# A change to a kernel

A Trainium2 kernel in Tile for eight cores. Each change is traced through the code before it is run; then its result is given, and at the end why.

## The inputs

From the reference program:

~~~python
kernel_name = 'mk_flamingo_gated_d1_seqx_r2_3557a7'
~~~

The reference program's inputs, by name, type and shape, before any split over the cores:

~~~text
x: bfloat16 [16, 512, 512]
ctx_1024: bfloat16 [16, 512, 512]
g_xattn: bfloat16 [1]
g_ffn: bfloat16 [1]
L0_xattn_Wq: bfloat16 [512, 1024]
L0_xattn_Wk: bfloat16 [512, 1024]
L0_xattn_Wv: bfloat16 [512, 1024]
L0_xattn_Wo: bfloat16 [1024, 512]
L0_ffn_W_r: bfloat16 [512, 512]
L0_ffn_W_k: bfloat16 [512, 512]
L0_ffn_W_v: bfloat16 [512, 512]
L0_ffn_mu_r: bfloat16 [512]
L0_ffn_mu_k: bfloat16 [512]
~~~

## The kernel

This version passes the check below.

~~~python
from concourse import mybir
import concourse.bass as bass
from concourse.libnrt import PhysicalAddress, get_dma_mask_from_physical, logical_to_physical_core_id
F32 = mybir.dt.float32
BF = mybir.dt.bfloat16
I32 = mybir.dt.int32
AF = mybir.ActivationFunctionType
ALU = mybir.AluOpType
B = 2
S = 512
D = 512
H = 16
NP = 8
VW = 66
EPS = 1e-5
CLAMP = 60.0
def input_shard_spec():
    ax = ("core_a", "core_b", "hbm")
    return {"x": (ax, None, None), "ctx_1024": (ax, None, None)}
def kernel(tc, ins, outs):
    nc = tc.nc
    out = outs[0]
    x_d, c_d = ins["x"], ins["ctx_1024"]
    groups = [list(range(8))]
    with (
        tc.sbuf_pool(name="const", bufs=1) as cst,
        tc.sbuf_pool(name="work", bufs=2) as wk,
        tc.sbuf_pool(name="recv", bufs=1) as rp,
        tc.psum_pool(name="ps_s", bufs=2) as ps_s,
        tc.psum_pool(name="ps_m", bufs=2) as ps_m,
        tc.psum_pool(name="ps_o", bufs=1) as ps_o,
        tc.psum_pool(name="ps_t", bufs=1) as ps_t,
    ):
        x_sb = [cst.tile([128, 4, D], BF, name=f"x{b}") for b in range(B)]
        c_sb = [wk.tile([128, 4, D], BF, name="raw", bufs=3) for b in range(B)]
        wq = cst.tile([128, 4, 1024], BF, name="wq")
        wk_ = cst.tile([128, 4, 1024], BF, name="wk_")
        wv = cst.tile([128, 4, 1024], BF, name="wv")
        wo = cst.tile([128, 8, D], BF, name="wo")
        wfrT = cst.tile([128, 4, D], BF, name="wfrT")
        wfkT = cst.tile([128, 4, D], BF, name="wfkT")
        wfvT = cst.tile([128, 4, D], BF, name="wfvT")
        def load_act(dst, src, b, lo=0, hi=4):
            nc.sync.dma_start(out=dst[:, lo:hi, :],
                              in_=src[b].rearrange("(t p) d -> p t d", p=128)[:, lo:hi, :])
        def load_w(dst, name, lo=None, hi=None):
            src = ins[name].rearrange("(c p) n -> p c n", p=128)
            if lo is None:
                nc.sync.dma_start(out=dst[:], in_=src)
            else:
                nc.sync.dma_start(out=dst[:, :, lo:hi], in_=src[:, :, lo:hi])
        load_act(c_sb[0], c_d, 0, 0, 2)
        load_act(c_sb[0], c_d, 0, 2, 4)
        load_act(x_sb[0], x_d, 0)
        load_w(wk_, "L0_xattn_Wk", 0, 512)
        load_w(wq, "L0_xattn_Wq", 0, 512)
        load_w(wv, "L0_xattn_Wv", 0, 512)
        load_w(wk_, "L0_xattn_Wk", 512, 1024)
        load_w(wq, "L0_xattn_Wq", 512, 1024)
        load_w(wv, "L0_xattn_Wv", 512, 1024)
        mu = cst.tile([128, 2, 4], BF, name="mu")
        g_raw = cst.tile([128, 2], BF, name="g_raw")
        wfk = wk.tile([128, 4, D], BF, name="raw", bufs=3)
        load_w(wfk, "L0_ffn_W_k")
        load_act(c_sb[1], c_d, 1)
        load_act(x_sb[1], x_d, 1)
        load_w(wo, "L0_xattn_Wo")
        nc.sync.dma_start(out=mu[:, 0, :], in_=ins["L0_ffn_mu_r"].rearrange("(c p) -> p c", p=128))
        nc.sync.dma_start(out=mu[:, 1, :], in_=ins["L0_ffn_mu_k"].rearrange("(c p) -> p c", p=128))
        nc.sync.dma_start(out=g_raw[:, 0:1], in_=ins["g_xattn"][:].partition_broadcast(128))
        nc.sync.dma_start(out=g_raw[:, 1:2], in_=ins["g_ffn"][:].partition_broadcast(128))
        wfr = wk.tile([128, 4, D], BF, name="raw", bufs=3)
        load_w(wfr, "L0_ffn_W_r")
        wfv = wk.tile([128, 4, D], BF, name="raw", bufs=3)
        load_w(wfv, "L0_ffn_W_v")
        ident = cst.tile([128, 128], BF, name="ident")
        nc.gpsimd.memset(ident[:], 1.0)
        nc.gpsimd.affine_select(ident[:], ident[:], [[-1, 128]], ALU.is_equal, 0.0,
                                base=0, channel_multiplier=1)
        vaug = [cst.tile([128, 4, H, VW], BF, name=f"vaug{b}") for b in range(B)]
        nc.gpsimd.memset(vaug[0][:, :, :, 64:66], 1.0)
        band = cst.tile([128, 2, 384], BF, name="band")
        nc.gpsimd.memset(band[:], 8.0 * CLAMP)
        for lo, sgn in ((0, -1), (256, 1)):
            blk = band[:, :, lo:lo + 128]
            nc.gpsimd.affine_select(blk, blk, [[0, 2], [sgn, 128]], ALU.is_ge, -16384.0,
                                    base=0, channel_multiplier=-sgn)
        nc.gpsimd.memset(vaug[1][:, :, :, 64:66], 1.0)
        every = [rp.tile([128, 7, D], BF, name=f"every{i}") for i in range(4)]
        for e in every:
            nc.gpsimd.memset(e[:].rearrange("p r d -> p (r d)").bitcast(F32), 0.0)
        muf = cst.tile([128, 2, 4], F32, name="muf")
        mub = cst.tile([128, 4, 128], BF, name="mub")
        gt = cst.tile([128, 2], F32, name="gt")
        rcs = cst.tile([128, 32, 4], F32, name="rcs")
        def small_consts():
            nc.vector.tensor_copy(muf[:], mu[:])
            nc.gpsimd.tensor_copy(mub[:], mu[:, 1, :].unsqueeze(2).to_broadcast([128, 4, 128]))
            nc.scalar.activation(gt[:], g_raw[:], AF.Tanh)
            nc.vector.tensor_scalar(gt[:, 1:2], gt[:, 1:2], 0.5, None, ALU.mult)
        def rstd_of(var, n):
            v = wk.tile([128, n], F32, name=f"nv{n}")
            nc.vector.tensor_scalar(v[:], var, EPS, None, ALU.add)
            y = wk.tile([128, n], F32, name=f"ny{n}", bufs=4)
            yi = y[:].bitcast(I32)
            nc.vector.tensor_scalar(yi, v[:].bitcast(I32), 1, None, ALU.logical_shift_right)
            nc.vector.tensor_scalar(yi, yi, -1.0, float(0x5F3759DF), ALU.mult, ALU.add)
            q = wk.tile([128, n], F32, name=f"nq{n}")
            for _ in range(2):
                if n == 1:
                    nc.vector.scalar_tensor_tensor(q[:], y[:], y[:], v[:], ALU.mult, ALU.mult)
                else:
                    nc.vector.tensor_tensor(q[:], y[:], y[:], ALU.mult)
                    nc.vector.tensor_tensor(q[:], q[:], v[:], ALU.mult)
                nc.vector.tensor_scalar(q[:], q[:], -0.5, 1.5, ALU.mult, ALU.add)
                nc.vector.tensor_tensor(y[:], y[:], q[:], ALU.mult)
            return y
        def transpose_block(dst, src, on_act=False):
            pt = ps_t.tile([128, 1024], BF, name="pt")
            for c in range(4):
                nc.tensor.transpose(pt[:, c * 128:(c + 1) * 128], src[:, c * 128:(c + 1) * 128], ident[:])
            res = pt[:, 0:512].rearrange("p (c t) -> p c t", c=4)
            if on_act:
                nc.scalar.activation(dst, res, AF.Copy)
            else:
                nc.vector.tensor_copy(dst, res)
        def stats(mv, src):
            st = wk.tile([128, 6], F32, name="st")
            nc.vector.bn_stats(st[:], src)
            nc.vector.bn_aggr(mv, st[:])
        cT = [None] * B
        xnT = [None] * B
        def prep_c(b, ts, on_act):
            if cT[b] is None:
                cT[b] = wk.tile([128, 4, S], BF, name="cT")
            for t in ts:
                transpose_block(cT[b][:, :, t * 128:(t + 1) * 128], c_sb[b][:, t, :], on_act)
        mv4 = {}
        def prep_x_stats(b):
            mv = wk.tile([128, 4, 2], F32, name="mv4")
            for t in range(4):
                stats(mv[:, t, :], x_sb[b][:, t, :])
            mv4[b] = (mv, rstd_of(mv[:, :, 1], 4))
        def prep_x(b, ts):
            if xnT[b] is None:
                xnT[b] = wk.tile([128, 4, S], BF, name="xnT")
            mv, rs = mv4[b]
            for t in ts:
                xn = wk.tile([128, D], BF, name="xn", bufs=2)
                nc.vector.tensor_scalar(xn[:], x_sb[b][:, t, :], mv[:, t, 0:1], rs[:, t:t + 1],
                                        ALU.subtract, ALU.mult)
                transpose_block(xnT[b][:, :, t * 128:(t + 1) * 128], xn[:], on_act=t % 2 == 1)
        def transpose_weight(raw, dst):
            for t in range(4):
                transpose_block(dst[:, :, t * 128:(t + 1) * 128], raw[:, t, :], on_act=t % 2 == 1)
        def proj_v(b, t, n):
            pm = ps_m.tile([128, 512], F32, name="pm")
            for c in range(4):
                nc.tensor.matmul(pm[:], lhsT=cT[b][:, c, t * 128:(t + 1) * 128],
                                 rhs=wv[:, c, n * 512:(n + 1) * 512], start=c == 0, stop=c == 3)
            nc.scalar.activation(vaug[b][:, t, n * 8:(n + 1) * 8, 0:64],
                                 pm[:].rearrange("p (h d) -> p h d", h=8), AF.Copy)
        kT, qT = {}, {}
        def proj(dst, nm, w, src, b, p):
            pm = ps_m.tile([128, 512], F32, name="pm")
            for c in range(4):
                nc.tensor.matmul(pm[:], lhsT=w[:, c, p * 128:(p + 1) * 128], rhs=src[b][:, c, :],
                                 start=c == 0, stop=c == 3)
            t = wk.tile([128, S], BF, name=nm, bufs=12)
            nc.scalar.activation(t[:], pm[:], AF.Copy)
            dst[b, p] = t
        def proj_k(b, p):
            proj(kT, "kT", wk_, cT, b, p)
        def proj_q(b, p):
            proj(qT, "qT", wq, xnT, b, p)
        def kblocks(i):
            return [j for j in (i - 1, i, i + 1) if 0 <= j < 4]
        def scores(b, i, p):
            js = kblocks(i)
            w = 128 * len(js)
            k, q = kT[b, p], qT[b, p]
            sp = ps_s.tile([128, 2, 512], F32, name="sp")
            for n, j in enumerate(js):
                for h in range(2):
                    nc.tensor.matmul(sp[:, h, n * 128:(n + 1) * 128],
                                     lhsT=k[64 * h:64 * h + 64, j * 128:(j + 1) * 128],
                                     rhs=q[64 * h:64 * h + 64, i * 128:(i + 1) * 128], start=True, stop=True)
            sc = wk.tile([128, 2, 384], F32, name="sc", bufs=3)
            off = 128 if i == 0 else 0
            PT = wk.tile([128, 2, 384], BF, name="PT", bufs=4)
            nc.vector.scalar_tensor_tensor(sc[:, :, 0:w], sp[:, :, 0:w], -8.0 * CLAMP,
                                           band[:, :, off:off + w], ALU.max, ALU.min)
            nc.scalar.activation(PT[:, :, 0:w], sc[:, :, 0:w], AF.Exp, scale=0.125)
            return PT
        ons, pos, ots = {}, {}, {}
        def attend(b, i, p, PT):
            js = kblocks(i)
            r = b * 4 + i
            if p == 0:
                ons[r] = wk.tile([128, 1024], BF, name="on", bufs=2)
            if p % 2 == 0:
                pos[r] = ps_o.tile([128, 4, 65], F32, name="po")
            po = pos[r]
            for h in range(2):
                for n, j in enumerate(js):
                    nc.tensor.matmul(po[:, 2 * (p % 2) + h, :], lhsT=PT[:, h, n * 128:(n + 1) * 128],
                                     rhs=vaug[b][:, j, 2 * p + h, 0:65],
                                     start=n == 0, stop=n == len(js) - 1)
            if p % 2:
                rc = rcs[:, r * 4 + p // 2, :].unsqueeze(2)
                nc.vector.reciprocal(rc, po[:, :, 64:65])
                g = p // 2
                nc.vector.tensor_tensor(ons[r][:, g * 256:(g + 1) * 256].rearrange("p (h d) -> p h d", h=4),
                                        po[:, :, 0:64], rc.to_broadcast([128, 4, 64]), ALU.mult)
            if p in (3, 7):
                if p == 3:
                    ots[r] = wk.tile([128, 8, 128], BF, name="ot", bufs=2)
                transpose_block(ots[r][:, p - 3:p + 1, :], ons[r][:, (p - 3) * 128:(p + 1) * 128])
        x1s = {}
        x2T = {}
        mixed = {}
        def out_proj(b, t):
            r = b * 4 + t
            pm = ps_m.tile([128, 512], F32, name="pm")
            for p in range(NP):
                nc.tensor.matmul(pm[:], lhsT=ots[r][:, p, :], rhs=wo[:, p, :],
                                 start=p == 0, stop=p == NP - 1)
            x1 = wk.tile([128, D], F32, name="x1", bufs=3)
            nc.vector.scalar_tensor_tensor(x1[:], pm[:], gt[:, 0:1], x_sb[b][:, t, :], ALU.mult, ALU.add)
            x1s[r] = x1
            mv = wk.tile([128, 2], F32, name="mv1", bufs=4)
            stats(mv[:], x1[:])
            rs = rstd_of(mv[:, 1:2], 1)
            nb = wk.tile([128, 1], F32, name="nb", bufs=4)
            nc.vector.scalar_tensor_tensor(nb[:], mv[:, 0:1], -1.0, rs[:], ALU.mult, ALU.mult)
            xn = wk.tile([128, D], BF, name="xn", bufs=2)
            nc.scalar.activation(xn[:], x1[:], AF.Identity, bias=nb[:], scale=rs[:])
            return xn
        def turn(b, t, xn):
            r = b * 4 + t
            x2 = wk.tile([128, 4, 130], BF, name="x2T", bufs=3)
            if t == 0:
                nc.gpsimd.memset(x2[:, :, 0:2], 0.0)
            else:
                nc.gpsimd.tensor_copy(x2[:, :, 0:2], x2T[r - 1][:, :, 128:130])
            transpose_block(x2[:, :, 2:130], xn[:], on_act=True)
            x2T[r] = x2
        def mix(b, t):
            r = b * 4 + t
            cur = x2T[r][:, :, 2:130]
            prv = x2T[r][:, :, 1:129]
            df = wk.tile([128, 4, 128], BF, name="df", bufs=2)
            nc.vector.tensor_tensor(df[:], cur, prv, ALU.subtract)
            xr = wk.tile([128, 4, 128], BF, name="xr", bufs=2)
            xk = wk.tile([128, 4, 128], BF, name="xk", bufs=2)
            nc.vector.tensor_tensor(xk[:], df[:], mub[:], ALU.mult)
            nc.vector.tensor_tensor(xk[:], xk[:], prv, ALU.add)
            for c in range(4):
                nc.gpsimd.tensor_scalar(xr[:, c, :], df[:, c, :], muf[:, 0, c:c + 1], None, ALU.mult)
            nc.gpsimd.tensor_tensor(xr[:], xr[:], prv, ALU.add)
            mixed[r] = (xr, xk)
        def ffn_k(b, t):
            xr, xk = mixed[b * 4 + t]
            pk = ps_m.tile([128, 512], F32, name="pm")
            for n in range(4):
                for c in range(4):
                    nc.tensor.matmul(pk[:, n * 128:(n + 1) * 128], lhsT=wfkT[:, c, n * 128:(n + 1) * 128],
                                     rhs=xk[:, c, :], start=c == 0, stop=c == 3)
            ka = wk.tile([128, 512], F32, name="ka", bufs=1)
            nc.scalar.activation(ka[:], pk[:], AF.Relu)
            ks = wk.tile([128, 512], BF, name="ks")
            nc.scalar.activation(ks[:], ka[:], AF.Square)
            return ks
        def ffn_r(b, t):
            xr, xk = mixed[b * 4 + t]
            pr = ps_m.tile([128, 512], F32, name="pm")
            for c in range(4):
                nc.tensor.matmul(pr[:], lhsT=xr[:, c, :], rhs=wfrT[:, c, :], start=c == 0, stop=c == 3)
            sg = wk.tile([128, D], F32, name="sg")
            nc.scalar.activation(sg[:], pr[:], AF.Tanh, scale=0.5)
            return sg
        def ffn_v(b, t, ks, sg):
            pv = ps_m.tile([128, 512], F32, name="pm")
            for c in range(4):
                nc.tensor.matmul(pv[:], lhsT=ks[:, c * 128:(c + 1) * 128], rhs=wfvT[:, c, :], start=c == 0, stop=c == 3)
            nc.vector.scalar_tensor_tensor(sg[:], sg[:], 1.0, pv[:], ALU.add, ALU.mult)
            y = wk.tile([128, D], BF, name="y")
            nc.vector.scalar_tensor_tensor(y[:], sg[:], gt[:, 1:2], x1s[b * 4 + t][:], ALU.mult, ALU.add)
            return y
        outv = out.rearrange("(r b) s d -> b s r d", r=8)
        def gather(cc, b, t, y):
            rows = slice(t * 128, (t + 1) * 128)
            nc.sync.dma_start(out=outv[b, rows, 0, :], in_=y[:])
            for arm in tc.SwitchCoreId([mybir.EngineType.Pool], n=256):
                first = arm.logical - arm.logical % 8
                phys = [logical_to_physical_core_id(first + r, arm.node_id_4, trn_type="TRN2") for r in range(8)]
                masks = [get_dma_mask_from_physical(p, phys[0]) for p in phys]
                r = arm.logical % 8
                if r:
                    to = PhysicalAddress.from_phys(phys[0])
                    cc.remote_dma(every[t][:, r - 1, :], y[:], remote_sem=cc.sems[t], pid=to.pnc,
                                  routing_id=to.rid, dma_engine_mask=masks[r])
                else:
                    if t == 0:
                        cc.wait_entry_barrier(synchronizes=[e[:] for e in every])
                    inc = sum(bin(m).count("1") for m in masks[1:])
                    cc.wait_inc(cc.sems[t], inc, acquire=[every[t][:]])
            nc.sync.dma_start(out=outv[b, rows, 1:8, :], in_=every[t][:])
        def post(b):
            with tc.collective(replica_groups=groups, shared_outs=[e[:] for e in every], sems=4,
                               stream=f"post{b}") as cc:
                for t in range(4):
                    while b * 4 + t not in done:
                        yield False
                    xn = out_proj(b, t)
                    yield True
                    yield True
                    turn(b, t, xn)
                    yield True
                    mix(b, t)
                    yield True
                    ks = ffn_k(b, t)
                    yield True
                    sg = ffn_r(b, t)
                    yield True
                    y = ffn_v(b, t, ks, sg)
                    gather(cc, b, t, y)
                    yield True
        done = set()
        def posts():
            yield from post(0)
            yield from post(1)
        units = [(r // 4, r % 4, p) for r in range(8) for p in range(NP)]
        before = {n: [] for n in range(64)}
        for p in range(NP):
            before[p] += [lambda p=p: proj_k(0, p), lambda p=p: proj_q(0, p)]
        before[2] += [lambda: proj_v(0, 0, 0), lambda: proj_v(0, 1, 0)]
        before[5] += [lambda: proj_v(0, 0, 1), lambda: proj_v(0, 1, 1)]
        before[8] += [small_consts, lambda: transpose_weight(wfk, wfkT)]
        before[9] += [lambda: proj_v(0, 2, 0), lambda: prep_c(1, (0, 1), False)]
        before[10] += [lambda: prep_c(1, (2, 3), False), lambda: prep_x_stats(1)]
        before[11] += [lambda: prep_x(1, (0, 1)), lambda: transpose_weight(wfr, wfrT)]
        before[12] += [lambda: prep_x(1, (2, 3)), lambda: proj_v(0, 2, 1)]
        before[13] += [lambda: transpose_weight(wfv, wfvT)]
        before[15] += [lambda: proj_v(0, 3, 0)]
        before[17] += [lambda: proj_v(0, 3, 1)]
        for p in range(4):
            before[19 + 3 * p] += [lambda p=p: proj_k(1, p)]
            before[20 + 3 * p] += [lambda p=p: proj_q(1, p)]
        for p in range(4, 8):
            before[32 + (p - 4)] += [lambda p=p: proj_k(1, p), lambda p=p: proj_q(1, p)]
        before[30] += [lambda: proj_v(1, 0, 0)]
        before[31] += [lambda: proj_v(1, 1, 0)]
        before[35] += [lambda: proj_v(1, 0, 1)]
        before[36] += [lambda: proj_v(1, 1, 1)]
        before[40] += [lambda: proj_v(1, 2, 0)]
        before[42] += [lambda: proj_v(1, 2, 1)]
        before[46] += [lambda: proj_v(1, 3, 0)]
        before[48] += [lambda: proj_v(1, 3, 1)]
        LA = 2
        prep_c(0, range(4), True)
        prep_x_stats(0)
        prep_x(0, range(4))
        back = posts()
        PTs = {}
        for n in range(64 + LA):
            if n < 64:
                for f in before[n]:
                    f()
                PTs[n] = scores(*units[n])
            m = n - LA
            if m >= 0:
                b, i, p = units[m]
                attend(b, i, p, PTs.pop(m))
                if p == 7:
                    done.add(b * 4 + i)
                next(back, None)
        for _ in back:
            pass
~~~

## The check

Each version is built for the chip and then run in the instruction-level simulator with its race detector on. The run must end, and the outputs must be finite and agree with the reference within bounds. A version can fail by a data race, a semaphore race, a deadlock, NaN or inf, wrong values, a read of memory that it has not written, or a refusal by the build. The simulator fills memory that was never written with NaN and refuses most reads of bytes that still belong to an earlier tile. Tile gives a tile its slot at its first write; tiles of one tag take their slots in the order in which the code first writes them, while other ready work may be reordered; a deadlock over slots is found when the kernel is built.

## Change 1, to the kernel above

~~~diff
--- before.py
+++ after.py
@@ -29,7 +29,7 @@
         tc.psum_pool(name="ps_s", bufs=2) as ps_s,
         tc.psum_pool(name="ps_m", bufs=2) as ps_m,
         tc.psum_pool(name="ps_o", bufs=1) as ps_o,
-        tc.psum_pool(name="ps_t", bufs=1) as ps_t,
+        tc.psum_pool(name="ps_t", bufs=2) as ps_t,
     ):
         x_sb = [cst.tile([128, 4, D], BF, name=f"x{b}") for b in range(B)]
         c_sb = [wk.tile([128, 4, D], BF, name="raw", bufs=3) for b in range(B)]
@@ -98,25 +98,22 @@
             nc.gpsimd.tensor_copy(mub[:], mu[:, 1, :].unsqueeze(2).to_broadcast([128, 4, 128]))
             nc.scalar.activation(gt[:], g_raw[:], AF.Tanh)
             nc.vector.tensor_scalar(gt[:, 1:2], gt[:, 1:2], 0.5, None, ALU.mult)
-        def rstd_of(var, n):
+        def rstd_of(eng, var, n):
             v = wk.tile([128, n], F32, name=f"nv{n}")
-            nc.vector.tensor_scalar(v[:], var, EPS, None, ALU.add)
+            eng.tensor_scalar(v[:], var, EPS, None, ALU.add)
             y = wk.tile([128, n], F32, name=f"ny{n}", bufs=4)
             yi = y[:].bitcast(I32)
-            nc.vector.tensor_scalar(yi, v[:].bitcast(I32), 1, None, ALU.logical_shift_right)
-            nc.vector.tensor_scalar(yi, yi, -1.0, float(0x5F3759DF), ALU.mult, ALU.add)
+            eng.tensor_scalar(yi, v[:].bitcast(I32), 1, None, ALU.logical_shift_right)
+            eng.tensor_scalar(yi, yi, -1.0, float(0x5F3759DF), ALU.mult, ALU.add)
             q = wk.tile([128, n], F32, name=f"nq{n}")
             for _ in range(2):
-                if n == 1:
-                    nc.vector.scalar_tensor_tensor(q[:], y[:], y[:], v[:], ALU.mult, ALU.mult)
-                else:
-                    nc.vector.tensor_tensor(q[:], y[:], y[:], ALU.mult)
-                    nc.vector.tensor_tensor(q[:], q[:], v[:], ALU.mult)
-                nc.vector.tensor_scalar(q[:], q[:], -0.5, 1.5, ALU.mult, ALU.add)
-                nc.vector.tensor_tensor(y[:], y[:], q[:], ALU.mult)
+                eng.tensor_tensor(q[:], y[:], y[:], ALU.mult)
+                eng.tensor_tensor(q[:], q[:], v[:], ALU.mult)
+                eng.tensor_scalar(q[:], q[:], -0.5, 1.5, ALU.mult, ALU.add)
+                eng.tensor_tensor(y[:], y[:], q[:], ALU.mult)
             return y
         def transpose_block(dst, src, on_act=False):
-            pt = ps_t.tile([128, 1024], BF, name="pt")
+            pt = ps_t.tile([128, 512], BF, name="pt")
             for c in range(4):
                 nc.tensor.transpose(pt[:, c * 128:(c + 1) * 128], src[:, c * 128:(c + 1) * 128], ident[:])
             res = pt[:, 0:512].rearrange("p (c t) -> p c t", c=4)
@@ -136,11 +133,11 @@
             for t in ts:
                 transpose_block(cT[b][:, :, t * 128:(t + 1) * 128], c_sb[b][:, t, :], on_act)
         mv4 = {}
-        def prep_x_stats(b):
+        def prep_x_stats(b, eng):
             mv = wk.tile([128, 4, 2], F32, name="mv4")
             for t in range(4):
                 stats(mv[:, t, :], x_sb[b][:, t, :])
-            mv4[b] = (mv, rstd_of(mv[:, :, 1], 4))
+            mv4[b] = (mv, rstd_of(eng, mv[:, :, 1], 4))
         def prep_x(b, ts):
             if xnT[b] is None:
                 xnT[b] = wk.tile([128, 4, S], BF, name="xnT")
@@ -187,9 +184,12 @@
                                      rhs=q[64 * h:64 * h + 64, i * 128:(i + 1) * 128], start=True, stop=True)
             sc = wk.tile([128, 2, 384], F32, name="sc", bufs=3)
             off = 128 if i == 0 else 0
-            PT = wk.tile([128, 2, 384], BF, name="PT", bufs=4)
             nc.vector.scalar_tensor_tensor(sc[:, :, 0:w], sp[:, :, 0:w], -8.0 * CLAMP,
                                            band[:, :, off:off + w], ALU.max, ALU.min)
+            return sc
+        def expo(b, i, p, sc):
+            w = 128 * len(kblocks(i))
+            PT = wk.tile([128, 2, 384], BF, name="PT", bufs=4)
             nc.scalar.activation(PT[:, :, 0:w], sc[:, :, 0:w], AF.Exp, scale=0.125)
             return PT
         ons, pos, ots = {}, {}, {}
@@ -212,38 +212,49 @@
                 g = p // 2
                 nc.vector.tensor_tensor(ons[r][:, g * 256:(g + 1) * 256].rearrange("p (h d) -> p h d", h=4),
                                         po[:, :, 0:64], rc.to_broadcast([128, 4, 64]), ALU.mult)
-            if p in (3, 7):
-                if p == 3:
-                    ots[r] = wk.tile([128, 8, 128], BF, name="ot", bufs=2)
-                transpose_block(ots[r][:, p - 3:p + 1, :], ons[r][:, (p - 3) * 128:(p + 1) * 128])
+        def flip_on(r, half):
+            if half == 0:
+                ots[r] = wk.tile([128, 8, 128], BF, name="ot", bufs=2)
+            transpose_block(ots[r][:, 4 * half:4 * half + 4, :], ons[r][:, 512 * half:512 * half + 512])
         x1s = {}
         x2T = {}
-        mixed = {}
+        mixed, kss, sgs = {}, {}, {}
         def out_proj(b, t):
             r = b * 4 + t
             pm = ps_m.tile([128, 512], F32, name="pm")
             for p in range(NP):
                 nc.tensor.matmul(pm[:], lhsT=ots[r][:, p, :], rhs=wo[:, p, :],
                                  start=p == 0, stop=p == NP - 1)
+            pms[r] = pm
+        pms, xns = {}, {}
+        def norm2(b, t):
+            r = b * 4 + t
             x1 = wk.tile([128, D], F32, name="x1", bufs=3)
-            nc.vector.scalar_tensor_tensor(x1[:], pm[:], gt[:, 0:1], x_sb[b][:, t, :], ALU.mult, ALU.add)
+            nc.vector.scalar_tensor_tensor(x1[:], pms.pop(r)[:], gt[:, 0:1], x_sb[b][:, t, :], ALU.mult, ALU.add)
             x1s[r] = x1
+            st = wk.tile([128, 6], F32, name="st")
+            nc.vector.bn_stats(st[:], x1[:])
             mv = wk.tile([128, 2], F32, name="mv1", bufs=4)
-            stats(mv[:], x1[:])
-            rs = rstd_of(mv[:, 1:2], 1)
+            nc.vector.bn_aggr(mv[:], st[:])
+            rs = rstd_of(nc.gpsimd, mv[:, 1:2], 1)
             nb = wk.tile([128, 1], F32, name="nb", bufs=4)
-            nc.vector.scalar_tensor_tensor(nb[:], mv[:, 0:1], -1.0, rs[:], ALU.mult, ALU.mult)
+            nc.gpsimd.tensor_tensor(nb[:], mv[:, 0:1], rs[:], ALU.mult)
+            nc.gpsimd.tensor_scalar(nb[:], nb[:], -1.0, None, ALU.mult)
+            xns[r] = (rs, nb)
+        def apply2(b, t):
+            r = b * 4 + t
+            rs, nb = xns[r]
             xn = wk.tile([128, D], BF, name="xn", bufs=2)
-            nc.scalar.activation(xn[:], x1[:], AF.Identity, bias=nb[:], scale=rs[:])
-            return xn
-        def turn(b, t, xn):
+            nc.scalar.activation(xn[:], x1s[r][:], AF.Identity, bias=nb[:], scale=rs[:])
+            xns[r] = xn
+        def turn(b, t):
             r = b * 4 + t
             x2 = wk.tile([128, 4, 130], BF, name="x2T", bufs=3)
             if t == 0:
                 nc.gpsimd.memset(x2[:, :, 0:2], 0.0)
             else:
                 nc.gpsimd.tensor_copy(x2[:, :, 0:2], x2T[r - 1][:, :, 128:130])
-            transpose_block(x2[:, :, 2:130], xn[:], on_act=True)
+            transpose_block(x2[:, :, 2:130], xns.pop(r)[:], on_act=True)
             x2T[r] = x2
         def mix(b, t):
             r = b * 4 + t
@@ -270,7 +281,7 @@
             nc.scalar.activation(ka[:], pk[:], AF.Relu)
             ks = wk.tile([128, 512], BF, name="ks")
             nc.scalar.activation(ks[:], ka[:], AF.Square)
-            return ks
+            kss[b * 4 + t] = ks
         def ffn_r(b, t):
             xr, xk = mixed[b * 4 + t]
             pr = ps_m.tile([128, 512], F32, name="pm")
@@ -278,11 +289,15 @@
                 nc.tensor.matmul(pr[:], lhsT=xr[:, c, :], rhs=wfrT[:, c, :], start=c == 0, stop=c == 3)
             sg = wk.tile([128, D], F32, name="sg")
             nc.scalar.activation(sg[:], pr[:], AF.Tanh, scale=0.5)
-            return sg
-        def ffn_v(b, t, ks, sg):
+            sgs[b * 4 + t] = sg
+        def ffn_v(b, t):
+            ks = kss.pop(b * 4 + t)
             pv = ps_m.tile([128, 512], F32, name="pm")
             for c in range(4):
                 nc.tensor.matmul(pv[:], lhsT=ks[:, c * 128:(c + 1) * 128], rhs=wfvT[:, c, :], start=c == 0, stop=c == 3)
+            pms[b * 4 + t] = pv
+        def finish(b, t):
+            sg, pv = sgs.pop(b * 4 + t), pms.pop(b * 4 + t)
             nc.vector.scalar_tensor_tensor(sg[:], sg[:], 1.0, pv[:], ALU.add, ALU.mult)
             y = wk.tile([128, D], BF, name="y")
             nc.vector.scalar_tensor_tensor(y[:], sg[:], gt[:, 1:2], x1s[b * 4 + t][:], ALU.mult, ALU.add)
@@ -306,74 +321,70 @@
                     inc = sum(bin(m).count("1") for m in masks[1:])
                     cc.wait_inc(cc.sems[t], inc, acquire=[every[t][:]])
             nc.sync.dma_start(out=outv[b, rows, 1:8, :], in_=every[t][:])
-        def post(b):
-            with tc.collective(replica_groups=groups, shared_outs=[e[:] for e in every], sems=4,
-                               stream=f"post{b}") as cc:
-                for t in range(4):
-                    while b * 4 + t not in done:
-                        yield False
-                    xn = out_proj(b, t)
-                    yield True
-                    yield True
-                    turn(b, t, xn)
-                    yield True
-                    mix(b, t)
-                    yield True
-                    ks = ffn_k(b, t)
-                    yield True
-                    sg = ffn_r(b, t)
-                    yield True
-                    y = ffn_v(b, t, ks, sg)
-                    gather(cc, b, t, y)
-                    yield True
-        done = set()
-        def posts():
-            yield from post(0)
-            yield from post(1)
+        def gathers():
+            for b in range(B):
+                with tc.collective(replica_groups=groups, shared_outs=[e[:] for e in every], sems=4,
+                                   stream=f"post{b}") as cc:
+                    for t in range(4):
+                        yield
+                        gather(cc, b, t, finish(b, t))
+            yield
+        gath = gathers()
+        next(gath)
+        NU = 64
         units = [(r // 4, r % 4, p) for r in range(8) for p in range(NP)]
-        before = {n: [] for n in range(64)}
+        A, Z = {}, {}
+        def put(where, n, *fs):
+            where.setdefault(n, []).extend(fs)
+        L = lambda f, *a: (lambda: f(*a))
+        for p in range(1, NP):
+            put(Z, p - 1, L(proj_k, 0, p), L(proj_q, 0, p))
+        put(Z, 0, L(proj_v, 0, 0, 0))
+        put(Z, 1, L(proj_v, 0, 1, 0))
+        put(Z, 3, L(proj_v, 0, 0, 1))
+        put(Z, 4, L(proj_v, 0, 1, 1))
+        put(Z, 5, small_consts, L(prep_x_stats, 1, nc.gpsimd))
+        for k, f in enumerate((L(proj_v, 0, 2, 0), L(prep_c, 1, (0, 1), True), L(prep_x, 1, (0,)),
+                               L(proj_v, 0, 2, 1), L(prep_c, 1, (2, 3), True), L(prep_x, 1, (1,)),
+                               L(transpose_weight, wfk, wfkT), L(proj_v, 0, 3, 0),
+                               L(prep_x, 1, (2,)), L(transpose_weight, wfr, wfrT), L(proj_v, 0, 3, 1),
+                               L(prep_x, 1, (3,)), L(transpose_weight, wfv, wfvT))):
+            put(Z, 7 + k, f)
         for p in range(NP):
-            before[p] += [lambda p=p: proj_k(0, p), lambda p=p: proj_q(0, p)]
-        before[2] += [lambda: proj_v(0, 0, 0), lambda: proj_v(0, 1, 0)]
-        before[5] += [lambda: proj_v(0, 0, 1), lambda: proj_v(0, 1, 1)]
-        before[8] += [small_consts, lambda: transpose_weight(wfk, wfkT)]
-        before[9] += [lambda: proj_v(0, 2, 0), lambda: prep_c(1, (0, 1), False)]
-        before[10] += [lambda: prep_c(1, (2, 3), False), lambda: prep_x_stats(1)]
-        before[11] += [lambda: prep_x(1, (0, 1)), lambda: transpose_weight(wfr, wfrT)]
-        before[12] += [lambda: prep_x(1, (2, 3)), lambda: proj_v(0, 2, 1)]
-        before[13] += [lambda: transpose_weight(wfv, wfvT)]
-        before[15] += [lambda: proj_v(0, 3, 0)]
-        before[17] += [lambda: proj_v(0, 3, 1)]
-        for p in range(4):
-            before[19 + 3 * p] += [lambda p=p: proj_k(1, p)]
-            before[20 + 3 * p] += [lambda p=p: proj_q(1, p)]
-        for p in range(4, 8):
-            before[32 + (p - 4)] += [lambda p=p: proj_k(1, p), lambda p=p: proj_q(1, p)]
-        before[30] += [lambda: proj_v(1, 0, 0)]
-        before[31] += [lambda: proj_v(1, 1, 0)]
-        before[35] += [lambda: proj_v(1, 0, 1)]
-        before[36] += [lambda: proj_v(1, 1, 1)]
-        before[40] += [lambda: proj_v(1, 2, 0)]
-        before[42] += [lambda: proj_v(1, 2, 1)]
-        before[46] += [lambda: proj_v(1, 3, 0)]
-        before[48] += [lambda: proj_v(1, 3, 1)]
-        LA = 2
-        prep_c(0, range(4), True)
-        prep_x_stats(0)
-        prep_x(0, range(4))
-        back = posts()
-        PTs = {}
-        for n in range(64 + LA):
-            if n < 64:
-                for f in before[n]:
+            put(Z, 21 + 2 * p, L(proj_k, 1, p))
+            put(Z, 22 + 2 * p, L(proj_q, 1, p))
+        put(Z, 31, L(proj_v, 1, 0, 0))
+        put(Z, 32, L(proj_v, 1, 1, 0))
+        put(Z, 36, L(proj_v, 1, 0, 1))
+        put(Z, 37, L(proj_v, 1, 1, 1))
+        put(Z, 39, L(proj_v, 1, 2, 0))
+        put(Z, 41, L(proj_v, 1, 2, 1))
+        put(Z, 46, L(proj_v, 1, 3, 0))
+        put(Z, 48, L(proj_v, 1, 3, 1))
+        for r in range(8):
+            b, t = r // 4, r % 4
+            n = 8 * r
+            for off, f in ((6, L(flip_on, r, 0)), (10, L(flip_on, r, 1)), (11, L(out_proj, b, t)),
+                           (12, L(norm2, b, t)), (13, L(apply2, b, t)), (14, L(turn, b, t)),
+                           (15, L(mix, b, t)), (16, L(ffn_k, b, t)), (17, L(ffn_r, b, t)),
+                           (18, L(ffn_v, b, t)), (19, lambda: next(gath))):
+                put(A, n + off, f)
+        E = mybir.EngineType
+        with tc.manual_schedule(engines={E.PE, E.Activation, E.DVE, E.Pool}):
+            prep_c(0, range(4), True)
+            prep_x_stats(0, nc.vector)
+            proj_k(0, 0)
+            prep_x(0, range(4))
+            proj_q(0, 0)
+            scs, PTs = {}, {}
+            for n in range(max(A) + 1):
+                if 1 <= n <= NU:
+                    PTs[n - 1] = expo(*units[n - 1], scs.pop(n - 1))
+                if n < NU:
+                    scs[n] = scores(*units[n])
+                for f in A.get(n, ()):
                     f()
-                PTs[n] = scores(*units[n])
-            m = n - LA
-            if m >= 0:
-                b, i, p = units[m]
-                attend(b, i, p, PTs.pop(m))
-                if p == 7:
-                    done.add(b * 4 + i)
-                next(back, None)
-        for _ in back:
-            pass
+                if 2 <= n < NU + 2:
+                    attend(*units[n - 2], PTs.pop(n - 2))
+                for f in Z.get(n, ()):
+                    f()
~~~

### Trace

1. The diff by hunk.
 - `ps_t` goes to `bufs=2`, and `pt` shrinks from `[128, 1024]` to `[128, 512]` BF.
 - `rstd_of` takes an engine; the `n == 1` fused form goes (tags nv, ny, nq).
 - `prep_x_stats` takes an engine.
 - `scores` returns `sc`; `expo` makes `PT`.
 - The transposes of `ons` move into `flip_on` (ot, pt).
 - `out_proj` is split into `out_proj`, `norm2` and `apply2`; `pms` and `xns` carry tiles between steps (pm, x1, mv1, nb, xn).
 - `turn`, `ffn_k`, `ffn_r`, `ffn_v` and `finish` use dictionaries; `pv` stays in PSUM across a step.
 - `gathers` replaces `post`; the collective semaphores are unchanged in number.
 - The tables `A` and `Z` replace `before` and the generator, and the main loop stands inside `manual_schedule` over PE, Activation, DVE and Pool.

2. PSUM size. `sp` is 2·512·4 = 4096 bytes, two banks, times two = 4 banks. `pm` takes 2. `po` is 4·65·4 = 1040 bytes, 1 bank. `pt` was 2048 bytes, 1 bank: 8 in all. Now `pt` is 1024 bytes, twice. Packed, both fit one bank: 8192 + 4096 + 1040 + 2048 = 15376 of 16384 bytes. Padded to a bank each, the total is 9 of 8. Tile is described as padding PSUM to one bank, so a refusal over space is a real suspicion. Against it, the passing code asked for 1024 columns and used only 512, which would be pointless if half a bank were always padded. It stays open and is weighed in the last step.

3. Operands of the new Pool work. `eng.tensor_scalar(yi, v[:].bitcast(I32), 1, None, ALU.logical_shift_right)` on Pool reads and writes SBUF `wk` tiles only. `mv`, `rs` and `nb` are SBUF too. The Trainium skill's PSUM page bars GpSimd from PSUM, and `norm2` reads `pms.pop(r)` with `nc.vector`, not Pool. The Newton steps are the former arithmetic with `y*y` and `*v` split. `nb` is `mean*rs`, then times -1: the same value. Whether Pool rounds the integer form as DVE does, the Trainium skill does not say beyond its note that the ordinary elementwise path is fp32; the shift is a bit operation. No fault follows from the printed lines.

4. Order inside one step `n`: `expo(n-1)`, `scores(n)`, the list `A[n]`, `attend(n-2)`, then the list `Z[n]`. First trips: `proj_k(0, 0)` and `proj_q(0, 0)` stand ahead of the loop. `Z[p-1]` makes kT and qT for p, read by `scores` at n = p. Step 0 writes p = 1, step 6 writes p = 7. Closed for batch 0.

5. Values of V. Unit 0 attends at step 2 and needs blocks 0 and 1, heads 0-7: `Z[0]`, `Z[1]`. Unit 4 attends at step 6 and needs heads 8-15: `Z[3]`, `Z[4]`. Unit 8 (step 10) needs block 2: k = 0, `Z[7]`. Unit 12 (step 14): k = 3, `Z[10]`. Unit 16 (step 18): k = 7, `Z[14]`. Unit 20 (step 22): k = 10, `Z[17]`. Batch 1: units 32, 36, 40, 44, 48, 52 attend at 34, 38, 42, 46, 50, 54, after 31/32, 36/37, 39, 41, 46, 48. All precede their reads.

6. Batch 1 K and Q. `prep_c(1, ...)` runs at 8 and 11, `prep_x(1, ...)` at 9, 12, 15, 18; stats are at step 5. `proj_k(1, p)` is at 21 + 2p and `proj_q(1, p)` at 22 + 2p; p = 7 gives 35 and 36, read by scores at 39. Slots: tag `kT` has 12, so k(1, 4) at step 29 needs k(0, 0) released; its last score is unit 24. k(1, 7) at 35 needs k(0, 3), last read at 27. Closed.

7. Can fixed engine order deadlock over `pm`, two slots? `out_proj(r)` at 8r+11 holds one until `norm2` at 8r+12, on DVE behind step 8r+12's `scores`. A second and third pm in between would stall PE ahead of those scores if slots rotate. `Z` at 11, 19, 27, 35, 43, 51, 59, 67 holds at most one projection: 27 has `proj_k(1, 3)`, 35 has `proj_k(1, 7)`. `ffn_v(r)` at 8r+18 holds `pv` until `finish` at 8r+19; `Z[26]` and `Z[34]` hold one `proj_q` each, `Z[18]` none. At 8r+11, `finish` of r-1 was put into the list before `out_proj(r)`, so its slot is released first. No cycle.

8. The back-end chain for r = 0. `flip_on(0, 0)` at 6 reads columns 0-511 of `ons`, written by attends of units 0-3 at steps 2-5. `flip_on(0, 1)` at 10 needs unit 7's attend, step 9. `out_proj` 11, `norm2` 12 with `gt` from `small_consts` in `Z[5]`, `apply2` 13, `turn` 14, `mix` 15 with `mub` and `muf` also from `Z[5]`. `xns[r]` is first the pair, then `xn`, popped by `turn`: consistent.

9. The FFN weights. Does each transposed weight exist before its first matmul? The enumerated tuple, placed by `put(Z, 7 + k, f)`: k = 6 is `transpose_weight, wfk, wfkT`, `Z[13]`; k = 9 is wfr, `Z[16]`; k = 12 is `L(transpose_weight, wfv, wfvT)`, `Z[19]`. Readers for r = 0: `ffn_k` at `A[16]`, after 13; `ffn_r` at `A[17]`, after 16; `(18, L(ffn_v, b, t))` at `A[18]`.

10. Follow the last one. At n = 18, `ffn_v(0, 0)` issues `nc.tensor.matmul(pv[:], lhsT=ks..., rhs=wfvT[:, c, :], ...)`. Is there another writer of `wfvT`? It comes from `cst.tile(...)`; no DMA or memset names it, since `load_w(wfv, "L0_ffn_W_v")` fills the raw tile. The sole writer is the call in `Z[19]`, emitted after `A[18]` by a whole step. Counting the tuple again: proj_v, prep_c, prep_x, proj_v, prep_c, prep_x (12), wfk (13), proj_v (14), prep_x (15), wfr (16), proj_v (17), prep_x (18), wfv (19). The count holds.

11. Dependencies are drawn from the order in which the code writes accesses, so the later write cannot serve the earlier read; it is ordered behind it. The tile also has no slot at the read, because its first write lies ahead. `ffn_v(0, 0)` therefore reads a tile that was never written, on every schedule. If it ran at all, the bytes would be NaN or another tile's.

12. Remaining places. `gathers` keeps the per-batch collective open across yields; eight `next(gath)` calls at 19, 27, ..., 75 cover the eight gathers, and the eighth closes the second collective and stops at the trailing `yield`. `x2T` with three slots, `x1` with three and `sg` with two follow the eight-step spacing of r without overlap trouble.

13. Weighing. The PSUM total of step 2 could refuse the build if half-bank tiles are padded. The read of `wfvT` at step 18, ahead of its only write in `Z[19]`, holds whatever the allocator does. The forecast is a read of memory never written, with a refusal over PSUM space as the second possibility.

Verdict before the run: it reads memory that it has not written, or goes out of bounds (chance of passing: 3 in 100).

### Result

The version was refused by the build.

~~~text
AssertionError: tensor_scalar on nc.gpsimd: op0=logical_shift_right and op1=bypass must each be one of bypass, add, subtract, mult, max, min, is_equal, is_gt, is_ge, is_le, is_lt, the Pool engine's TENSOR_SCALAR op set (neuron-cc: NCC_IXCG966 "Instruction engine check failed (Pool)"; a bit-vector op pair is a Vector-engine-only form there, NCC_IBIR766). not_equal and the bit-vector ops run on nc.vector.tensor_scalar; divide, pow, mod and abs_max on neither engine's tensor_scalar
~~~

## Trying a fix

The message names tensor_scalar on nc.gpsimd with op0=logical_shift_right, op1=bypass: the halving shift in rstd_of. The change turned nc.vector into eng there, and both prep_x_stats(1, nc.gpsimd) and norm2 pass nc.gpsimd. Step 3 let that line through. The other Pool tensor_scalar calls use mult and add, which the printed set holds. The shift has to stand on nc.vector, for every caller; the arithmetic around it can stay on Pool. A second fault waits behind it, recounted as in steps 9 and 10: wfvT is written in Z[19] but read by ffn_v(0, 0) in A[18]. The write has to come by Z[17], so it moves to k = 10; proj_v(0, 3, 1) lands in Z[18], before its reader at step 22, and prep_x(1, (3,)) in Z[19], before proj_q(1, 0) in Z[22].

~~~diff
--- before.py
+++ after.py
@@ -104,5 +104,5 @@
             y = wk.tile([128, n], F32, name=f"ny{n}", bufs=4)
             yi = y[:].bitcast(I32)
-            eng.tensor_scalar(yi, v[:].bitcast(I32), 1, None, ALU.logical_shift_right)
+            nc.vector.tensor_scalar(yi, v[:].bitcast(I32), 1, None, ALU.logical_shift_right)
             eng.tensor_scalar(yi, yi, -1.0, float(0x5F3759DF), ALU.mult, ALU.add)
             q = wk.tile([128, n], F32, name=f"nq{n}")
@@ -348,6 +348,7 @@
                                L(proj_v, 0, 2, 1), L(prep_c, 1, (2, 3), True), L(prep_x, 1, (1,)),
                                L(transpose_weight, wfk, wfkT), L(proj_v, 0, 3, 0),
-                               L(prep_x, 1, (2,)), L(transpose_weight, wfr, wfrT), L(proj_v, 0, 3, 1),
-                               L(prep_x, 1, (3,)), L(transpose_weight, wfv, wfvT))):
+                               L(prep_x, 1, (2,)), L(transpose_weight, wfr, wfrT),
+                               L(transpose_weight, wfv, wfvT), L(proj_v, 0, 3, 1),
+                               L(prep_x, 1, (3,)))):
             put(Z, 7 + k, f)
         for p in range(NP):
~~~

The shift now runs on an engine that has it, and wfvT is written one step before its first read. The vector shift waits for the Pool add ahead of it in the same order, so no cycle arises; pm holds pv and one projection at step 18, within two slots. The main risk is PSUM: two pt tiles padded to a bank each would make nine banks of eight. The collective opened ahead of manual_schedule is a smaller one. Chance of passing: 52 in 100.

The patched version was refused by the build.

~~~text
ValueError: Not enough space for pool "ps_t" with 4 kb per partition, max_allocated=0 in MemoryType.PSUM. There was 1 banks left
Pool allocated at kernel.py:32
~~~

### A second try, on top of the first

The first two faults are gone from the report and a third one, which the first one hid, now shows: the space suspected in step 2. The message gives pool "ps_t" 4 kb per partition with 1 bank left. The change set bufs=2 there; each pt tile of 512 BF columns fills 1024 bytes but is padded to a bank of 2 KiB, so two ask for 4 kb. The earlier pools take 4 banks for sp, 2 for pm and 1 for po, seven of eight. A repair has to bring ps_t down to one bank or free another. ps_t is the place: ps_m needs both slots, since pv stays in one over Z[18] while a projection takes the other, and sp keeps its pair. The line ps_t bufs=2 is itself the fault and goes back to one.

~~~diff
--- before.py
+++ after.py
@@ -30,5 +30,5 @@
         tc.psum_pool(name="ps_m", bufs=2) as ps_m,
         tc.psum_pool(name="ps_o", bufs=1) as ps_o,
-        tc.psum_pool(name="ps_t", bufs=2) as ps_t,
+        tc.psum_pool(name="ps_t", bufs=1) as ps_t,
     ):
         x_sb = [cst.tile([128, 4, D], BF, name=f"x{b}") for b in range(B)]
~~~

The total becomes 4 + 2 + 1 + 1 = 8 banks, as in the passing kernel. Each pt is copied out by the instruction written right after its four transposes, so in the fixed engine order the next pt only waits for an earlier copy and no slot deadlock follows. What remains is later stages not yet reached: deadlock over other slots, and the collectives beside manual_schedule, whose sends on Pool now stand in a fixed order. Chance of passing: 73 in 100.

The patched version passed the check.

The run confirms that `ps_t` fits with one slot and the whole patched version passes; it was not run on a chip. The patches cure the faults for the check and give up the second `pt` slot, so the next transposes wait for the previous copy. `ps_s` with one slot would also free space, untested. "The first two faults are gone from the report" is loose for `wfvT`: no message ever reported it, and hunk 2 was never tested alone.

## Why change 1 failed

Three rules decide the case. The op list in the first message has no shift: Pool's `tensor_scalar` lacks the bit-vector ops, which belong to `nc.vector`. Before the change every line of `rstd_of` stood on `nc.vector`, so the shift never met that list.

The second rule is about order. A later write cannot serve a read written before it, so a weight's transpose must be emitted before its first matmul. In the kernel before the change, `before[13]` filled `wfvT`, while the first `ffn_v` followed unit 7's attend by several steps of the generator. That this read would have been refused follows from the printed order, not from a message.

The third rule is in the second message: each PSUM slot is padded to a bank, however small its tile. Halving `pt` therefore saved nothing, and doubling `bufs` cost a bank that was not there. Before the change one slot of `pt` filled the last bank.

On a chip. The build refuses this version, so no program exists and nothing reaches a chip.

The trace in hindsight. Step 3 is the false step. It quoted the exact line, checked where the operands lie and that the arithmetic stays the same, asked how Pool rounds, and ended with "the shift is a bit operation. No fault follows from the printed lines." That took legality on Pool for granted. The printed code showed a bit-vector op moved off `nc.vector` by `eng`; the op list itself stands only in the message.

Steps 9 to 11 found a second fault that the printed code bears out, although no run reported it, since the first try mended it together with the shift.

Step 2 reckoned both totals, and its padded total of 9 banks of 8 was the right one. Its argument against padding, that a tile of 1024 columns half used would be pointless, misled: an odd size in old code proves no packing. Step 13 ranked the read first and space second, and left out the fault that the build met first.

To carry over. When a helper's engine becomes a parameter and a caller passes `nc.gpsimd`, check each op in the helper against Pool's op set; a bit-vector op such as `logical_shift_right` in `tensor_scalar` must stay on `nc.vector` or be rewritten with listed ops. Count PSUM in whole banks per slot, and write every tile, a transposed weight included, ahead of its first reader in the order of the code.
